# Moving the weight-norm sums earlier in each attention step: the order of the bank 7 work on TensorE and VectorE, and the semaphore waits around it

A Trainium2 kernel in raw Bass, reviewed for correctness before it was run.

## The reference

~~~python
import numpy as np
import jax
import jax.numpy as jnp
def _softmax(x, axis=-1):
    return jax.nn.softmax(x, axis=axis)
def _gelu(x):
    return jax.nn.gelu(x, approximate=True)
def _silu(x):
    return jax.nn.silu(x)
def _sigmoid(x):
    return jax.nn.sigmoid(x)
def _layernorm(x, axis=-1, eps=1e-05):
    m = jnp.mean(x, axis=axis, keepdims=True)
    v = jnp.var(x, axis=axis, keepdims=True)
    return (x - m) / jnp.sqrt(v + eps)
def _scatter_add(tgt, idx, src, axis=0):
    return tgt.at[idx].add(src)
def _segment_sum(src, seg, n):
    return jax.ops.segment_sum(src, seg, n)
kernel_name = 'mk_flamingo_gated_d1_seqx_r4_a3a7af'
def setup_inputs(seed: int=0):
    np.random.seed(seed)
    _w = jnp.asarray
    def _rec_inputs():
        import jax
        import jax.numpy as jnp
        _rk = jax.random.key(seed)
        x = 2.818e-05 + 1 * jax.random.normal(jax.random.fold_in(_rk, 1), (16, 256, 256), jnp.float32)
        _lenS = 256 - jax.random.randint(jax.random.fold_in(_rk, 7), (16,), 0, max(1, 256 // 4) + 1, jnp.int32)
        _lenS2 = 256 - jax.random.randint(jax.random.fold_in(_rk, 8), (16,), 0, max(1, 256 // 4) + 1, jnp.int32)
        _ctx_1024P = jax.random.normal(jax.random.fold_in(_rk, 11), (16, 16, 256), jnp.float32)
        _ctx_1024c = jax.random.dirichlet(jax.random.fold_in(_rk, 511), 0.3 * jnp.ones((16,), jnp.float32), (16, 256))
        _ctx_1024t = jnp.einsum('bsk,bkd->bsd', _ctx_1024c, _ctx_1024P)
        _ctx_1024t = _ctx_1024t * jax.lax.rsqrt(jnp.mean(jnp.square(_ctx_1024t)) + 1e-12) * 0.953939
        ctx_1024 = 7.22013e-05 + 1.00017 * (_ctx_1024t + 0.3 * jax.random.normal(jax.random.fold_in(_rk, 611), (16, 256, 256), jnp.float32))
        _g = jax.random.normal(jax.random.fold_in(_rk, 9001), (2, 1), jnp.float32)
        _g = jnp.sign(_g) * jnp.maximum(jnp.abs(_g), 1.0) + (_g == 0) * 1.0
        g_xattn = _g[0]
        g_ffn = _g[1]
        return (x, ctx_1024, g_xattn, g_ffn)
    x, ctx_1024, g_xattn, g_ffn = _rec_inputs()
    def _L0_xattn_setup():
        import jax, jax.numpy as jnp
        import numpy as np
        INPUT_SIZE = 256
        HIDDEN_SIZE = 256
        key = jax.random.key(seed)
        kq, kc, k1, k2, k3 = jax.random.split(key, 5)
        B, LQ, LC = (8, 256, 512)
        q = jax.random.normal(kq, (B, LQ, INPUT_SIZE), dtype=jnp.float32)
        c = jax.random.normal(kc, (B, LC, INPUT_SIZE), dtype=jnp.float32)
        s = 1.0 / np.sqrt(INPUT_SIZE)
        wq = jax.random.normal(k1, (INPUT_SIZE, HIDDEN_SIZE), dtype=jnp.float32) * s
        wk = jax.random.normal(k2, (INPUT_SIZE, HIDDEN_SIZE), dtype=jnp.float32) * s
        wv = jax.random.normal(k3, (INPUT_SIZE, HIDDEN_SIZE), dtype=jnp.float32) * s
        return {'q': q, 'c': c, 'wq': wq, 'wk': wk, 'wv': wv}
    _L0_xattn_all = _L0_xattn_setup()
    _L0_xattn_in = {k: v for k, v in _L0_xattn_all.items() if k in ('wq', 'wk', 'wv')}
    del _L0_xattn_all
    def _L0_ffn_setup():
        import jax, jax.numpy as jnp
        import numpy as np
        TOP_K = 2
        key = jax.random.key(seed)
        ks = jax.random.split(key, 5)
        B, S, D, H, E = (2, 512, 256, 704, 8)
        x = jax.random.normal(ks[0], (B, S, D), dtype=jnp.float32)
        Wg = jax.random.normal(ks[1], (E, D), dtype=jnp.float32) * 0.02
        W1 = jax.random.normal(ks[2], (E, H, D), dtype=jnp.float32) * 0.02
        W2 = jax.random.normal(ks[3], (E, H, D), dtype=jnp.float32) * 0.02
        W3 = jax.random.normal(ks[4], (E, D, H), dtype=jnp.float32) * 0.02
        return {'x': x, 'Wg': Wg, 'W1': W1, 'W2': W2, 'W3': W3}
    _L0_ffn_all = _L0_ffn_setup()
    _L0_ffn_in = {k: v for k, v in _L0_ffn_all.items() if k in ('Wg', 'W1', 'W2', 'W3')}
    del _L0_ffn_all
    return {'x': x, 'ctx_1024': ctx_1024, 'g_xattn': g_xattn, 'g_ffn': g_ffn, 'L0_xattn_wq': _L0_xattn_in['wq'], 'L0_xattn_wk': _L0_xattn_in['wk'], 'L0_xattn_wv': _L0_xattn_in['wv'], 'L0_ffn_Wg': _L0_ffn_in['Wg'], 'L0_ffn_W1': _L0_ffn_in['W1'], 'L0_ffn_W2': _L0_ffn_in['W2'], 'L0_ffn_W3': _L0_ffn_in['W3']}
def reference(x, ctx_1024, g_xattn, g_ffn, L0_xattn_wq, L0_xattn_wk, L0_xattn_wv, L0_ffn_Wg, L0_ffn_W1, L0_ffn_W2, L0_ffn_W3):
    import jax
    import jax.numpy as jnp
    def _L0_xattn_ref(q, c, wq, wk, wv):
        import jax, jax.numpy as jnp
        import numpy as np
        INPUT_SIZE = 256
        HIDDEN_SIZE = 256
        Q = jnp.einsum('bld,dh->blh', c, wq)
        K = jnp.einsum('bld,dh->blh', q, wk)
        V = jnp.einsum('bld,dh->blh', q, wv)
        attn = jnp.einsum('bch,bqh->bcq', Q, K)
        attn = jax.nn.softmax(attn, axis=2)
        out = jnp.einsum('bcq,bqh->bch', attn, V)
        return out
    def _L0_ffn_ref(x, Wg, W1, W2, W3):
        import jax, jax.numpy as jnp
        import numpy as np
        TOP_K = 2
        B, S, D = x.shape
        E = Wg.shape[0]
        xt = x.reshape(B * S, D)
        scores = xt @ Wg.T
        topk_scores, topk_idx = jax.lax.top_k(scores, TOP_K)
        gate = jax.nn.silu(jnp.einsum('td,ehd->teh', xt, W1))
        up = jnp.einsum('td,ehd->teh', xt, W2)
        y = jnp.einsum('teh,edh->ted', gate * up, W3)
        onehot = jax.nn.one_hot(topk_idx, E, dtype=x.dtype)
        w = jnp.einsum('tke,tk->te', onehot, topk_scores)
        out = jnp.einsum('te,ted->td', w, y)
        return out.reshape(B, S, D)
    x = x + jnp.tanh(g_xattn[0]) * _L0_xattn_ref(ctx_1024, _layernorm(x, axis=-1), L0_xattn_wq, L0_xattn_wk, L0_xattn_wv)
    x = x + jnp.tanh(g_ffn[0]) * _L0_ffn_ref(_layernorm(x, axis=-1), L0_ffn_Wg, L0_ffn_W1, L0_ffn_W2, L0_ffn_W3)
    return x
_drawn_inputs = setup_inputs
def setup_inputs(seed=0):
    import zlib
    import numpy as np
    out = dict(_drawn_inputs(seed))
    spreads = {}
    factors = {'L0_ffn_Wg': 5.229, 'L0_ffn_W1': 4.704, 'L0_ffn_W2': 4.632, 'L0_ffn_W3': 4.647}
    for name, (base, spread) in spreads.items():
        noise = np.random.default_rng([zlib.crc32(name.encode()), seed]).standard_normal(out[name].shape)
        drawn = base * np.exp(spread * noise) if base else spread * noise
        out[name] = jnp.asarray(drawn.astype(out[name].dtype))
    for name, factor in factors.items():
        out[name] = (out[name] * factor).astype(out[name].dtype)
    return out
~~~

## The kernel before

This version passed the check below.

Parts that the change does not touch are left out, as marked.

~~~python
from contextlib import ExitStack
import numpy as np
import concourse.bass as bass
from concourse import mybir
ALU = mybir.AluOpType
ACT = mybir.ActivationFunctionType
F32 = mybir.dt.float32
BF16 = mybir.dt.bfloat16
F16 = mybir.dt.float16
I32 = mybir.dt.int32
U32 = mybir.dt.uint32
AX_X = mybir.AxisListType.X
P = 128
EPS = 1e-5
TOP_K = 2
ONE = 1 << 23
XN_EXP = 11
def gated_cross_attention_and_experts(nc, x, ctxT, g_xattn, g_ffn, wqT, wkT, wv, WgT, W1T, W2T, W3T, out):
    B, S, D = x.shape
    E = WgT.shape[1]
    H = W3T.shape[0]
    T = B * S
    KD = D // P
    KT = S // P
    NT = T // P
    KF = H // P
    HL = H - KF * P
    KH = KF + 1
    KM = 2 * KF + 1
    HM = KF * P
    N2 = 2 * P
    HB = H // 2
    HEAD = 31
    ROW = D + 16
    W_AT, ID_AT = D, D + E
    RING = 10
    REGION = T + P
    MOE_TILES = (TOP_K * T + E * (P - 1)) // P
    BANK = 512
    ARENA = 6656
    COUNTED = 8
    COUNT_STEP = 13
    ROWS = 3
    PAIRS = 32
    SINGLES = MOE_TILES - 2 * PAIRS
    SLOTS = PAIRS + SINGLES
    EARLY = 8
    LATE_PAIRS = PAIRS - EARLY
    LATE = 2 * LATE_PAIRS + SINGLES
    AT_STEP = {2: 0, 3: 1, 5: 2, 6: 3, 8: 4, 9: 5, 11: 6, 12: 7, 14: 8, 15: 9}
    AT_PAIR = {0: 10, 1: 11, 2: 12, 3: 13, 4: 14, 5: 15}
    IN_STEPS = len(AT_STEP)
    STEP_OF = {m: n for n, m in AT_STEP.items()}
# ... lines 54 to 58 left out
    PARTS = [(0, 0), (1, 0), (0, 1)]
    CONSTS = 2
    UNROLL = 8
# ... lines 62 to 68 left out
    xs = nc.dram_tensor("rows_by_expert", (E * REGION, ROW), F32, kind="Internal").ap()
    with ExitStack() as ctx:
        def sb(name, shape, dt=F32):
            return ctx.enter_context(nc.sbuf_tensor(name, shape, dt))
        def sem(name):
            return ctx.enter_context(nc.semaphore(name))
        psum = ctx.enter_context(nc.psum_tensor("psum", [P, 8, BANK], F32))
        bank = [psum[:, i, :] for i in range(8)]
        arena = ctx.enter_context(nc.sbuf_tensor("arena", [P, ARENA], F32))
# ... lines 78 to 89 left out
        ssq = sb("ssq", [P, 2])
        halves = sb("halves", [P, 3, E], I32)
        w_scale = sb("w_scale", [P, 2], I32)
        w_unscale = sb("w_unscale", [P, 3, E], I32)
        wq_t = carve(5120, [KD, D])
# ... lines 95 to 204 left out
        s_ssq = sem("s_ssq")
        s_half = sem("s_half")
        s_scale = sem("s_scale")
        s_hi12 = sem("s_hi12")
        s_hi3 = sem("s_hi3")
# ... lines 210 to 245 left out
        s_rt = sem("s_rt")
        s_rcopy = sem("s_rcopy")
        s_top = sem("s_top")
        s_idx = sem("s_idx")
# ... lines 250 to 253 left out
        s_rank = sem("s_rank")
        s_place = sem("s_place")
        s_placed = sem("s_placed")
        s_slot = sem("s_slot")
        s_scat = [sem(f"s_scat{k}") for k in range(2)]
        s_cnt = sem("s_cnt")
        s_plan = sem("s_plan")
        s_pad_at = sem("s_pad_at")
        s_map = sem("s_map")
# ... lines 263 to 289 left out
        cnt_ps = bank[7][:, 128:128 + E]
        ssq_ps = bank[7][:, 192:194]
        wg_sum_ps = bank[6][:, 0:E]
        flat_ps = psum[:].rearrange("p a b -> p (a b)")
# ... lines 294 to 316 left out
        def wait_alone(eng, s, v):
# ... lines 318 to 321 left out
            elif v > 0:
                eng.wait_ge(s, v)
        def live(m):
            return 0 <= m < B
        def half_of(m):
            return STEP_OF[m] % 2 if m < IN_STEPS else m % 2
        def rstd_made(m):
            return STEP_OF[m] + 2 if m < IN_STEPS else STEP_OF[IN_STEPS - 1] + 2 + m - IN_STEPS + 1
        def alone(m):
            return m >= IN_STEPS or STEP_OF[m] - 1 not in AT_STEP
        def take_experts(eng, held, expert, i, n):
            eng.load(held[UNROLL - n:], e_i[0:1, bass.ds(i, n)])
# ... lines 334 to 353 left out
        def _(sp):
# ... lines 355 to 392 left out
            for m in range(B):
                if live(m + 4):
                    load_x(m + 4)
                if live(m + 2):
                    load_ctx(m + 2)
                    load_w12(m + 2)
                if m % 2 == 1 and live(m + 1):
                    load_w3((m + 1) // 2)
            sp.wait_ge(s_map, 1)
# ... lines 402 to 431 left out
        def _(pool):
# ... lines 433 to 456 left out
            def deviations(n):
                k = n % 2
                a, b = (0 if n in AT_STEP else KT), (2 * KT if live(n + 1) else KT)
                if n in AT_STEP:
                    pool.wait_ge(s_mv2, AT_STEP[n] + 1)
                if live(n + 1):
                    pool.wait_ge(s_mv1, n + 2)
                    at_least(pool, s_exp, n)
                if n in AT_STEP:
                    at_least(pool, s_rcopy, AT_STEP[n] - (not alone(AT_STEP[n])))
                    ins = pool.tensor_scalar(var_eps[:, k, 0:KT], mv2[:, AT_STEP[n] % 2, :, 1], EPS, 2.0 ** (-2 * XN_EXP),
                                             ALU.add, ALU.mult)
                if live(n + 1):
                    ins = pool.tensor_scalar(var_eps[:, k, KT:2 * KT], mv1[:, 1 - k, :, 1], EPS, None, ALU.add)
                ins.then_inc(s_ve, 1)
                pool.wait_ge(s_ve, n + 2)
                pool.tensor_tensor(rstd[:, k, a:b], var_eps[:, k, a:b], neg_half[:, a:b], ALU.pow).then_inc(s_rstd, 1)
            def second_deviations(m):
                k = m % 2
                pool.wait_ge(s_mv2, m + 1)
                pool.wait_ge(s_rcopy, m - 1)
                pool.tensor_scalar(var_eps[:, k, 0:KT], mv2[:, k, :, 1], EPS, 2.0 ** (-2 * XN_EXP), ALU.add, ALU.mult).then_inc(s_ve, 1)
                pool.wait_ge(s_ve, rstd_made(m))
# ... lines 480 to 534 left out
        def _(act):
# ... lines 536 to 576 left out
            for n in range(-1, B):
                k, e = n % 2, n // 2
                if n == 0:
                    gates_of_branches()
                if live(n):
                    act.wait_ge(s_z, n + 1)
                    act.activation(z_s, z_ps, ACT.Copy).then_inc(s_z_copied, 1)
                    act.wait_ge(s_v, n + 1)
                    act.activation(v_s[:, k], v_ps, ACT.Copy, scale=tanh_g[:, 0:1]).then_inc(s_v_copied, 1)
                if n in AT_STEP:
                    copy_rows(AT_STEP[n])
                if live(n - 1):
                    copy_probs(n - 1)
                if n in AT_STEP:
                    norm_rows(AT_STEP[n])
                if live(n - 2):
                    store_rows(n - 2)
                if live(n):
                    act.wait_ge(s_scale, n + 1)
                    act.activation(w12[0][:, :, n * H:(n + 1) * H], w12_in[:, k], ACT.Copy,
                                   scale=w_scale[:, 0:1].bitcast(F32)).then_inc(s_hi12, 1)
                    exponents(n)
                if n == B - 1:
                    act.activation(silu_first[:], tanh_g[:], ACT.Silu)
                if live(n + 1):
                    act.wait_ge(s_t1, n + 2)
                    act.activation(x_t, t1_ps, ACT.Copy).then_inc(s_t1_copied, 1)
                if live(n) and k == 1:
                    act.activation(w3[0][:, :, e * D:(e + 1) * D], w3_in[:], ACT.Copy,
                                   scale=w_scale[:, 1:2].bitcast(F32)).then_inc(s_hi3, 1)
                if live(n + 1):
                    squares(n + 1)
            held = [act.alloc_register(f"expert_{u}") for u in range(UNROLL)]
# ... lines 610 to 646 left out
                if on(i - 2) and pair(i - 2):
                    copy_product(i - 2, (k4 - 2) % 4, 1)
                if at in AT_PAIR:
                    copy_rows(AT_PAIR[at], x10_ps)
                if on(i + 1):
                    copy_turned(i + 1, 1 - k)
                if on(i) and pair(i):
                    high(i, k)
                if at in AT_PAIR:
                    norm_rows(AT_PAIR[at])
                if at == 0:
                    store_rows(B - 2)
                    store_rows(B - 1)
                if on(i - 1):
                    copy_product(i - 1, (k4 - 1) % 4, 0)
                if on(i) and not pair(i):
                    high(i, k)
            act.wait_ge(s_unit, 1)
            act.wait_ge(s_map, 1)
            over_slots(act, moe_step, lambda i, n: take_experts(act, held, expert, i, n), lambda: act.wait_ge(s_map, 2))
        @block.tensor
        def _(pe):
            pe.wait_ge(s_wk, 16)
            pe.wait_ge(s_centred, 3)
            for i in range(KD):
                for h in range(KD):
                    ins = pe.matmul(z_ps[:, i, :], wk_t[:, h, i * P:(i + 1) * P], wq_t[:, h, :],
                                    start=(h == 0), stop=(h == KD - 1))
            ins.then_inc(s_qk, 1)
            pe.wait_ge(s_const, CONSTS)
            def turn(dst, src, rows, cols, ident=ident):
                for c in range(cols):
                    for t in range(rows):
                        ins = pe.transpose(dst[:, c, t * P:(t + 1) * P], src[:, t, c * P:(c + 1) * P], ident[:])
                return ins
            def product(dst, left, right):
                for t in range(2):
                    for c in range(2):
                        ins = pe.matmul(dst[:, t, :], left[:, c, t * P:(t + 1) * P], right[:, c, :],
                                        start=(c == 0), stop=(c == 1))
                return ins
            def turn_probs(m):
                pe.wait_ge(s_exp, m + 1)
                at_least(pe, s_pt_copied, m)
                turn(pt_ps, probs, KT, KT).then_inc(s_pt, 1)
            def rank(m):
                pe.wait_ge(s_rcopy, m + 1)
                pe.wait_ge(s_seen1, m + 1)
                pe.matmul(rank_ps, before[:], mask[:].rearrange("p t e -> p (t e)"), start=True, stop=False)
                pe.matmul(rank_ps, ones[:], seen[:, m % 2].rearrange("p t e -> p (t e)"),
                          start=False, stop=True).then_inc(s_rank, 1)
            def values(m):
                pe.wait_ge(s_pt_copied, m + 1)
                pe.wait_ge(s_v_copied, m + 1)
                at_least(pe, s_x2, m)
                product(o_ps, probs_t, v_s[:, m % 2]).then_inc(s_pv, 1)
            def turn_rows(m, to=t2_ps):
                pe.wait_ge(s_x2, m + 1)
                at_least(pe, s_t2_copied, m)
                turn(to, xa[:, x_at(m):x_at(m) + KT, :], KT, KD).then_inc(s_t2, 1)
            def router(m):
                pe.wait_ge(s_t2_copied, m + 1)
                at_least(pe, s_rcopy, m)
                at_least(pe, s_place, m - (not alone(m)))
                if m < IN_STEPS:
                    pe.wait_ge(s_half, STEP_OF[m])
                pe.wait_ge(s_wg, 1)
                for t in range(KT):
                    for c in range(KD):
                        ins = pe.matmul(rt_ps[:, t * E:(t + 1) * E], x2_t[:, c, t * P:(t + 1) * P], wg_c[:, c, :],
                                        start=(c == 0), stop=(c == KD - 1))
                ins.then_inc(s_rt, 1)
            def count(m):
                pe.wait_ge(s_seen, m)
                pe.matmul(cnt_ps, ones[:], seen[:, m % 2, 0, :], start=True, stop=True).then_inc(s_cnt, 1)
            def weight_sum(u):
                pe.wait_ge(s_sq, u + 1)
                at_least(pe, s_half, u)
                w = 1 + u % 2
                pe.matmul(ssq_ps[:, 0:w], ones_f[:], ssq[:, 0:w], start=True, stop=True).then_inc(s_ssq, 1)
            for n in range(-1, B):
                k = n % 2
                if live(n):
                    if n == 0:
                        pe.wait_ge(s_qk_copied, 1)
                    pe.wait_ge(s_ctx[k], 16 * (n // 2) + 16)
                    at_least(pe, s_z_copied, n)
                    product(z_ps, qk, ctx_s[:, k]).then_inc(s_z, 1)
                    at_least(pe, s_v_copied, n)
                    if n == 0:
                        pe.wait_ge(s_w, 32)
                    product(v_ps, ctx_s[:, k], wv_s).then_inc(s_v, 1)
                if n == 0:
                    for c in range(KD):
                        ins = pe.matmul(wg_sum_ps, ones_f[:], wg_s[:, c, :], start=(c == 0), stop=(c == KD - 1))
                    ins.then_inc(s_wg_sum, 1)
                if n in AT_STEP:
                    turn_rows(AT_STEP[n])
                if live(n - 1):
                    turn_probs(n - 1)
                if live(n):
                    pe.wait_ge(s_z_copied, n + 1)
                    pe.wait_ge(s_t1_copied, n + 1)
                    product(sc_ps, x_t, z_s).then_inc(s_sc, 1)
                if n in AT_STEP:
                    router(AT_STEP[n])
                if n == COUNT_STEP:
                    count(COUNTED)
                if n - 1 in AT_STEP:
                    rank(AT_STEP[n - 1])
                if live(n):
                    weight_sum(n)
                if live(n - 1):
                    values(n - 1)
                if live(n + 1):
                    m = n + 1
                    pe.wait_ge(s_x[m % RING], 16 * (m // RING) + 16)
                    at_least(pe, s_t1_copied, m)
                    turn(t1_ps, xa[:, x_at(m):x_at(m) + KT, :], KT, KD).then_inc(s_t1, 1)
            pe.wait_ge(s_lo12, 2 * E)
            pe.wait_ge(s_map, 1)
            def to_hidden(chunks, e, k):
                for j in chunks:
                    for q, w_part in enumerate((0, 1)):
                        for c in range(KD):
                            for x_part in range(2 - w_part):
                                ins = pe.matmul(flat_ps[:, j * N2:(j + 1) * N2], w12[w_part][:, c, bass.ds(e * (2 * H) + j * P, P)],
                                                xg_t[:, k, x_part, c, :], start=(q == 0 and c == 0 and x_part == 0),
                                                stop=(q == 1 and c == KD - 1))
                return ins
            def to_hidden_rows(dst, at, n, e, k):
                for q, (x_part, w_part) in enumerate(PARTS):
                    for c in range(KD):
                        ins = pe.matmul(dst, xg_t[:, k, x_part, c, 0:P], w12[w_part][:, c, bass.ds(e * (2 * H) + at, n)],
                                        start=(q == 0 and c == 0), stop=(q == len(PARTS) - 1 and c == KD - 1))
                return ins
            def turn_gathered(i, j, k):
                pe.wait_ge(s_row[k], landed(i, j))
                for half in range(2 if pair(i) else 1):
                    for h in range(2):
                        for c in range(KD):
                            at = h * (D // 2) + c * (P // 2)
                            ins = pe.transpose(xt_ps[:, h, c, half * P:(half + 1) * P],
                                               xg[:, k, half, at:at + P // 2].bitcast(F16), ident16[:])
                ins.then_inc(s_xt, 1)
            def turn_hidden(i):
                pe.wait_ge(s_hmul, i + 1)
                for c in range(KH):
                    at = P + c * P if c < KF else 0
                    ins = pe.transpose(ht_ps[:, c * P:(c + 1) * P], hid[:, at:at + P], ident[:])
                ins.then_inc(s_ht, 1)
            def to_output(i, k4, h, e):
                n = N2 if pair(i) else P
                t, _, t8 = tiles(i, k4)[h]
                pe.wait_ge(s_lo, i + 1)
                at_least(pe, s_y_copied, t)
                parts = [(c, 0, c) for c in range(KH)] + [(c, 1, c) for c in range(KH)] + [(KH + c, 0, c) for c in range(KF)]
                for q, (c, w_part, r) in enumerate(parts):
                    ins = pe.matmul(y_ps[t8 % 2], hid_p[k4 % 2][:, c * n + h * P:c * n + (h + 1) * P],
                                    w3[w_part][:, r, bass.ds(e * D, D)], start=(q == 0), stop=(q == len(parts) - 1))
                ins.then_inc(s_y, 1)
            held = [pe.alloc_register(f"expert_{u}") for u in range(UNROLL)]
            earlier = [pe.alloc_register(f"expert_before_{u}") for u in range(2)]
            expert = {}
            for u in range(2):
                pe.reg_mov(held[UNROLL - 2 + u], 0)
            def take(i, n):
                for u in range(2):
                    pe.reg_mov(earlier[u], held[UNROLL - 2 + u])
                    expert[u - 2] = pe.snap(earlier[u], min_val=0, max_val=E - 1)
                take_experts(pe, held, expert, i, n)
            def moe_step(i, j, k4, u, on):
                k = k4 % 2
                at = i if isinstance(i, int) else None
                if on(i):
                    if at == 0:
                        turn_probs(B - 1)
# ... lines 824 to 838 left out
                    if at is not None and at - 1 in AT_PAIR:
                        rank(AT_PAIR[at - 1])
                        if AT_PAIR[at - 1] == B - 1:
                            count(B)
                if on(i - 2) and pair(i - 2):
                    to_output(i - 2, (k4 - 2) % 4, 1, expert[u - 2])
                if on(i):
                    at_least(pe, s_hmul, i)
                    if at == 0:
                        to_hidden(range(KH, KM - 1), expert[u], k)
                        pe.wait_ge(s_x2, B)
                        to_hidden(range(KM - 1, KM), expert[u], k).then_inc(s_u, 1)
                        rank(IN_STEPS - 1)
                    elif pair(i):
                        to_hidden(range(KH, KM), expert[u], k).then_inc(s_u, 1)
# ... lines 854 to 875 left out
        def _(dve):
            dve.wait_ge(s_const, CONSTS)
            def scales(half_exp, ssq_at, scale_at, s_h, s_s, n):
                dve.tensor_scalar(half_exp, ssq_at.bitcast(I32), 24, None, ALU.logical_shift_right).then_inc(s_h, 1)
                dve.wait_ge(s_h, n + 1)
                dve.tensor_scalar(scale_at, half_exp, -float(ONE), 203.0 * ONE, ALU.mult, ALU.add).then_inc(s_s, 1)
            def unscale(dst, half_exp, less):
                return dve.tensor_scalar(dst, half_exp, float(ONE), float((51 - less) * ONE), ALU.mult, ALU.add)
            def centre_router():
                dve.wait_ge(s_wg_sum, 1)
# ... lines 886 to 889 left out
            def lo12(u):
                e, k = u // 2, u % 2
                dve.wait_ge(s_hi12, u + 1)
                for c in range(KD):
                    ins = dve.scalar_tensor_tensor(out=w12[1][:, c, u * H:(u + 1) * H], in0=w12_in[:, k, c],
                                                   scalar=w_scale[:, 0:1].bitcast(F32), in1=w12[0][:, c, u * H:(u + 1) * H],
                                                   op0=ALU.mult, op1=ALU.subtract)
                ins.then_inc(s_lo12, 1)
            def lo3(e):
                dve.wait_ge(s_hi3, e + 1)
                dve.scalar_tensor_tensor(out=w3[1][:, :, e * D:(e + 1) * D], in0=w3_in[:], scalar=w_scale[:, 1:2].bitcast(F32),
                                         in1=w3[0][:, :, e * D:(e + 1) * D], op0=ALU.mult, op1=ALU.subtract).then_inc(s_lo3, 1)
            def centre():
# ... lines 903 to 934 left out
            def slots(m):
                k = m % 2
                dve.wait_ge(s_rank, m + 1)
                dve.tensor_tensor(place[:], rank_ps.rearrange("p (t e) -> p t e", t=KT),
                                  region_of[:].unsqueeze(1).to_broadcast([P, KT, E]), ALU.add).then_inc(s_place, 1)
                dve.wait_ge(s_place, m + 1)
                dve.tensor_tensor(placed[:], hot[:], place[:].unsqueeze(2).to_broadcast([P, KT, TOP_K, E]),
                                  ALU.mult).then_inc(s_placed, 1)
# ... lines 943 to 973 left out
            def choose(m):
# ... lines 975 to 994 left out
                for t in range(KT):
                    ins = dve.scalar_tensor_tensor(out=xn2r[:, m % ROWS, t, W_AT:W_AT + E], in0=rt_ps[:, t * E:(t + 1) * E],
                                                   scalar=rstd[:, half_of(m), t:t + 1], in1=mask[:, t, :], op0=ALU.mult, op1=ALU.mult)
                ins.then_inc(s_rcopy, 1)
                dve.wait_ge(s_seen1, m + 1)
                dve.tensor_tensor(seen[:, 1 - k, 0, :], seen[:, k, 1, :], mask[:, 1, :], ALU.add).then_inc(s_seen, 1)
            def units():
                dve.wait_ge(s_half, B)
                dve.wait_ge(s_tanh, 1)
                unscale(w_unscale[:, 0:2, :], halves[:, 0:2, :], XN_EXP)
                unscale(w_unscale[:, 2, :], halves[:, 2, :], XN_EXP)
                dve.tensor_scalar(h_unit[:, 0, :], halves[:, 0, :], -float(ONE), float((203 - HEAD) * ONE), ALU.mult, ALU.add)
                link(dve.tensor_scalar(h_unit[:, 1, :], halves[:, 0, :], float(ONE), float((51 + HEAD) * ONE), ALU.mult, ALU.add))
                link(dve.tensor_tensor(unscale_y[:], w_unscale[:, 1, :].bitcast(F32), w_unscale[:, 2, :].bitcast(F32), ALU.mult))
                dve.scalar_tensor_tensor(out=unscale_y[:], in0=unscale_y[:], scalar=tanh_g[:, 1:2], in1=h_unit[:, 1, :].bitcast(F32),
                                         op0=ALU.mult, op1=ALU.mult).then_inc(s_unit, 1)
            plan = [0]
            def link(ins):
                plan[0] += 1
                ins.then_inc(s_plan, 1)
                dve.wait_ge(s_plan, plan[0])
            def full_pairs():
                plan[0] += 1
                dve.wait_ge(s_plan, plan[0])
                link(dve.tensor_scalar(ntile[:], cnt_i[:], N2.bit_length() - 1, None, ALU.logical_shift_right))
                dve.tensor_scalar(begin[:, 0:E], ntile[:], -float(N2), float(REGION), ALU.mult, ALU.add)
# ... lines 1021 to 1030 left out
                early_rows = row_i[:, 0:2 * EARLY].rearrange("p (n h) -> p n h", h=2)
                dve.tensor_copy(early_rows[:, :, 0], early_row)
                dve.tensor_scalar(early_rows[:, :, 1], early_row, float(P), None, ALU.add).then_inc(s_map, 1)
                link(dve.tensor_tensor(done[:], ends[:, 0:E], ntile[:], ALU.subtract))
                dve.tensor_scalar(done[:], done[:], float(EARLY), None, ALU.min)
                link(dve.tensor_scalar(ends[:, 0:E], ends[:, 0:E], float(EARLY), None, ALU.min))
                link(dve.tensor_tensor(done[:], ends[:, 0:E], done[:], ALU.subtract))
            def pads():
                dve.tensor_tensor(pad_f[:], cnt_ps[0:1], region_of[0:1, :], ALU.add)
                link(dve.tensor_scalar(cnt_i[:], cnt_ps[0:1], float(P - 1), None, ALU.add))
                dve.tensor_copy(pad_i[:], pad_f[:]).then_inc(s_pad_at, 1)
                link(dve.tensor_scalar(ntile[:], cnt_i[:], P.bit_length() - 1, None, ALU.logical_shift_right))
                dve.tensor_scalar(late_half, iota_t[:], 1, None, ALU.logical_shift_right)
                link(dve.scalar_tensor_tensor(out=left[:], in0=done[:], scalar=-2.0, in1=ntile[:], op0=ALU.mult, op1=ALU.add))
                dve.tensor_scalar(late_slot, late_half, float(LATE_PAIRS), None, ALU.min)
                dve.scalar_tensor_tensor(out=late_odd, in0=late_half[:, 0:2 * LATE_PAIRS], scalar=-2.0, in1=iota_t[:, 0:2 * LATE_PAIRS],
                                         op0=ALU.mult, op1=ALU.add)
                link(dve.tensor_scalar(half_of_left[:], left[:], 1, None, ALU.logical_shift_right))
                link(dve.tensor_scalar(length[:, 0:E], half_of_left[:], 2.0, None, ALU.mult))
                link(dve.tensor_tensor(length[:, E:2 * E], left[:], length[:, 0:E], ALU.subtract))
            def other_slots():
                dve.scalar_tensor_tensor(out=begin[:, 0:E], in0=done[:], scalar=float(N2), in1=region_of[0:1, :], op0=ALU.mult, op1=ALU.add)
                for g in range(2):
                    ins = dve.tensor_tensor(late_upto[:, g * E:(g + 1) * E, :], upto[0:1],
                                            length[:, g * E:(g + 1) * E].unsqueeze(1).to_broadcast([1, E, E]), ALU.mult)
                link(ins)
                dve.scalar_tensor_tensor(out=begin[:, E:2 * E], in0=length[:, 0:E], scalar=float(P), in1=begin[:, 0:E],
                                         op0=ALU.mult, op1=ALU.add)
                link(dve.tensor_reduce(ends[:], late_upto, AX_X, ALU.add))
                dve.tensor_tensor(gap[:, 0:2 * E - 1], begin[:, 1:2 * E], begin[:, 0:2 * E - 1], ALU.subtract)
                dve.tensor_scalar(real_pairs[:], ends[:, E - 1:E], 0.5, None, ALU.mult)
                link(dve.tensor_scalar(ends[:, E:2 * E], ends[:, E:2 * E], ends[:, E - 1:E], None, ALU.add))
                link(dve.scalar_tensor_tensor(out=gap[:, 0:2 * E - 1], in0=length[:, 0:2 * E - 1], scalar=-float(P), in1=gap[:, 0:2 * E - 1],
                                              op0=ALU.mult, op1=ALU.add))
                dve.tensor_scalar(late_over, late_slot, real_pairs[:, 0:1], 0.0, ALU.subtract, ALU.max)
                link(dve.scalar_tensor_tensor(out=late_odd, in0=late_slot[:, 0:2 * LATE_PAIRS], scalar=real_pairs[:, 0:1], in1=late_odd,
                                              op0=ALU.is_ge, op1=ALU.mult))
                link(dve.tensor_tensor(late_at, iota_t[:], late_over, ALU.subtract))
                link(dve.scalar_tensor_tensor(out=late_at[:, 0:2 * LATE_PAIRS], in0=late_odd, scalar=float(2 * LATE),
                                              in1=late_at[:, 0:2 * LATE_PAIRS], op0=ALU.mult, op1=ALU.add))
                link(dve.tensor_tensor(late_past, ends[:].unsqueeze(1).to_broadcast([1, LATE, 2 * E]),
                                       late_at.unsqueeze(2).to_broadcast([1, LATE, 2 * E]), ALU.is_le))
                link(dve.tensor_reduce(late_e, late_past, AX_X, ALU.add))
                link(dve.tensor_tensor(late_past, late_past, gap[:].unsqueeze(1).to_broadcast([1, LATE, 2 * E]), ALU.mult))
                dve.tensor_scalar(late_over, late_e, float(E), float(E), ALU.is_ge, ALU.mult)
                link(dve.tensor_reduce(late_row, late_past, AX_X, ALU.add))
                dve.tensor_tensor(late_e, late_e, late_over, ALU.subtract)
                link(dve.scalar_tensor_tensor(out=late_row, in0=late_at, scalar=float(P), in1=late_row, op0=ALU.mult, op1=ALU.add))
                dve.tensor_scalar(e_i[:, EARLY:PAIRS], late_e[:, 0:2 * LATE_PAIRS].rearrange("p (n h) -> p n h", h=2)[:, :, 0],
                                  float(E - 1), None, ALU.min)
                dve.tensor_scalar(e_i[:, PAIRS:SLOTS], late_e[:, 2 * LATE_PAIRS:LATE], float(E - 1), None, ALU.min)
                dve.tensor_scalar(row_i[:, 2 * EARLY:MOE_TILES], late_row, begin[:, 0:1], pad_f[:, E - 1:E], ALU.add, ALU.min).then_inc(s_map, 1)
            centre()
            for n in range(-2, B):
                k, e = n % 2, n // 2
                if n == 0:
                    centre_router()
                if n - 1 in AT_STEP:
                    choose(AT_STEP[n - 1])
                if live(n + 2):
                    first_moments(n + 2)
                if n in AT_STEP:
                    high_rows(AT_STEP[n])
                if live(n):
                    dve.wait_ge(s_ssq, n + 1)
                if n == COUNT_STEP:
                    dve.wait_ge(s_cnt, 1)
                    dve.tensor_scalar(cnt_i[:], cnt_ps[0:1], 0.0, None, ALU.add).then_inc(s_plan, 1)
                if n - 1 in AT_STEP:
                    slots(AT_STEP[n - 1])
                if live(n):
                    half_exp = halves[:, k:1 + 2 * k, e]
                    scales(half_exp, ssq_ps[:, 0:1 + k], w_scale[:, 0:1 + k], s_half, s_scale, n)
                    maxima(n)
                if n == COUNT_STEP:
                    full_pairs()
                if n == B - 1:
                    lo12(n)
                if live(n - 1):
                    residual(n - 1)
                if n + 1 in AT_STEP:
                    second_moments(AT_STEP[n + 1])
                if live(n) and n < B - 1:
                    lo12(n)
                    if k == 1:
                        lo3(e)
            second_moments(IN_STEPS)
            units()
            lo3(E - 1)
            choose(IN_STEPS - 1)
            held = [dve.alloc_register(f"expert_{u}") for u in range(UNROLL)]
            expert = {}
            def weights_and_rows(i, j, k4, e):
                ts = tiles(i, k4)
                k, n, at = k4 % 2, len(ts), ts[0][2]
                dve.wait_ge(s_row[k], landed(i, j))
                if not (isinstance(i, int) and i < 4):
                    dve.wait_ge(s_y_copied, ts[-1][0] - 7)
                dve.tensor_scalar(wsum[:, at:at + n].unsqueeze(2), meta[:, k, 0:n, bass.ds(e, 1)], unscale_y[:, bass.ds(e, 1)], None,
                                  ALU.mult).then_inc(s_wsum, 1)
                if not (isinstance(i, int) and i < 4):
                    for t, half, t8 in ts:
                        dve.wait_ge(s_add[t8 % 2], 16 * (half - 3))
                dve.tensor_copy(id_s[:, at:at + n].unsqueeze(2), meta[:, k, 0:n, E:E + 1].bitcast(I32)).then_inc(s_id, 1)
            def mixed(i, e):
                dve.wait_ge(s_silu, i + 1)
                at_least(dve, s_lo, i)
                dve.scalar_tensor_tensor(out=hid[HL:P, KF * N2:KH * N2], in0=ul_ps, scalar=h_unit[HL:P, 0, bass.ds(e, 1)].bitcast(F32),
                                         in1=act_g[HL:P, KF * N2:KH * N2], op0=ALU.mult, op1=ALU.mult).then_inc(s_h5, 1)
            def combined(i, e):
                dve.wait_ge(s_u, i + 1)
                if pair(i):
                    dve.scalar_tensor_tensor(out=hid[:, 0:KF * N2], in0=u_ps, scalar=h_unit[:, 0, bass.ds(e, 1)].bitcast(F32),
                                             in1=act_g[:, 0:KF * N2], op0=ALU.mult, op1=ALU.mult).then_inc(s_hmul, 1)
                else:
                    dve.wait_ge(s_silu, i + 1)
                    at_least(dve, s_lo, i)
                    if i == PAIRS:
                        dve.memset(hid[:, 0:HL], 0.0)
                    dve.scalar_tensor_tensor(out=hid[:, HL:HL + H].rearrange("p (b h) -> p b h", b=2), in0=u1_ps,
                                             scalar=h_unit[:, 0, bass.ds(e, 1)].bitcast(F32),
                                             in1=act_g[:, 0:H].rearrange("p (b h) -> p b h", b=2),
                                             op0=ALU.mult, op1=ALU.mult).then_inc(s_hmul, 1)
            def low(i, k):
                n = N2 if pair(i) else P
                full = hid if pair(i) else ht_ps
                dve.wait_ge(s_hi, i + 1)
                dve.tensor_tensor(hid_p[k][0:HL, KF * n:KH * n], full[HL:P, KF * n:KH * n], hid_p[k][HL:P, KF * n:KH * n], ALU.subtract)
                dve.tensor_tensor(hid_p[k][:, KH * n:KM * n], full[:, 0:KF * n], hid_p[k][:, 0:KF * n], ALU.subtract).then_inc(s_lo, 1)
            def moe_step(i, j, k4, u, on):
                k = k4 % 2
                at = i if isinstance(i, int) else None
                chosen = at is not None and at - 1 in AT_PAIR
                if chosen:
                    choose(AT_PAIR[at - 1])
                if on(i):
                    if pair(i):
                        mixed(i, expert[u])
# ... lines 1169 to 1189 left out
def kernel(x, ctx_1024, g_xattn, g_ffn, L0_xattn_wq, L0_xattn_wk, L0_xattn_wv, L0_ffn_Wg, L0_ffn_W1, L0_ffn_W2, L0_ffn_W3):
# ... lines 1191 to 1208 left out
    for name, a in laid.items():
        a = np.ascontiguousarray(a)
        arrays[f"in_{name}"] = a
        args.append(nc.dram_tensor(f"in_{name}", a.shape, mybir.dt.from_np(a.dtype), kind="ExternalInput").ap())
    args.append(nc.dram_tensor("out_0", (x.shape[0] * x.shape[1] + P, x.shape[2]), F32, kind="ExternalOutput").ap())
# ... lines 1214 to 1217 left out
~~~

## The change

The expert weights' power-of-two scale should be ready earlier in each step, so that ScalarE and VectorE can start splitting `w12` sooner. `weight_sum(n)` is therefore issued before the score product, and `scales(n)` runs on VectorE directly after the `s_ssq` wait, ahead of `slots` and the count read. Because the small PSUM results are now produced in another order, `weight_sum` gains waits on `s_rcopy`, `s_place` and `s_plan`. `router` waits for one more `s_half`, and `count` moves behind `rank`.

~~~diff
--- before.py
+++ after.py
@@ -708,9 +708,9 @@
                 pe.wait_ge(s_t2_copied, m + 1)
                 at_least(pe, s_rcopy, m)
                 at_least(pe, s_place, m - (not alone(m)))
                 if m < IN_STEPS:
-                    pe.wait_ge(s_half, STEP_OF[m])
+                    pe.wait_ge(s_half, STEP_OF[m] + 1)
                 pe.wait_ge(s_wg, 1)
                 for t in range(KT):
                     for c in range(KD):
                         ins = pe.matmul(rt_ps[:, t * E:(t + 1) * E], x2_t[:, c, t * P:(t + 1) * P], wg_c[:, c, :],
@@ -721,8 +721,14 @@
                 pe.matmul(cnt_ps, ones[:], seen[:, m % 2, 0, :], start=True, stop=True).then_inc(s_cnt, 1)
             def weight_sum(u):
                 pe.wait_ge(s_sq, u + 1)
                 at_least(pe, s_half, u)
+                if u - 1 in AT_STEP:
+                    pe.wait_ge(s_rcopy, AT_STEP[u - 1] + 1)
+                if u - 2 in AT_STEP:
+                    pe.wait_ge(s_place, AT_STEP[u - 2] + 1)
+                if u == COUNT_STEP + 1:
+                    pe.wait_ge(s_plan, 1)
                 w = 1 + u % 2
                 pe.matmul(ssq_ps[:, 0:w], ones_f[:], ssq[:, 0:w], start=True, stop=True).then_inc(s_ssq, 1)
             for n in range(-1, B):
                 k = n % 2
@@ -744,19 +750,18 @@
                     turn_rows(AT_STEP[n])
                 if live(n - 1):
                     turn_probs(n - 1)
                 if live(n):
+                    weight_sum(n)
                     pe.wait_ge(s_z_copied, n + 1)
                     pe.wait_ge(s_t1_copied, n + 1)
                     product(sc_ps, x_t, z_s).then_inc(s_sc, 1)
                 if n in AT_STEP:
                     router(AT_STEP[n])
+                if n - 1 in AT_STEP:
+                    rank(AT_STEP[n - 1])
                 if n == COUNT_STEP:
                     count(COUNTED)
-                if n - 1 in AT_STEP:
-                    rank(AT_STEP[n - 1])
-                if live(n):
-                    weight_sum(n)
                 if live(n - 1):
                     values(n - 1)
                 if live(n + 1):
                     m = n + 1
@@ -1092,16 +1097,16 @@
                 if n in AT_STEP:
                     high_rows(AT_STEP[n])
                 if live(n):
                     dve.wait_ge(s_ssq, n + 1)
+                    half_exp = halves[:, k:1 + 2 * k, e]
+                    scales(half_exp, ssq_ps[:, 0:1 + k], w_scale[:, 0:1 + k], s_half, s_scale, n)
                 if n == COUNT_STEP:
                     dve.wait_ge(s_cnt, 1)
                     dve.tensor_scalar(cnt_i[:], cnt_ps[0:1], 0.0, None, ALU.add).then_inc(s_plan, 1)
                 if n - 1 in AT_STEP:
                     slots(AT_STEP[n - 1])
                 if live(n):
-                    half_exp = halves[:, k:1 + 2 * k, e]
-                    scales(half_exp, ssq_ps[:, 0:1 + k], w_scale[:, 0:1 + k], s_half, s_scale, n)
                     maxima(n)
                 if n == COUNT_STEP:
                     full_pairs()
                 if n == B - 1:
~~~

## The check

The check is the build for the chip, then a run in the instruction-level simulator with its race detector on. The run must end, and the outputs must be finite and agree with the reference within bounds. The ways it can end:

A. it passes
B. a data race: two accesses to the same memory (SBUF, PSUM or DRAM) that nothing orders, a PSUM bank conflict among them
C. a semaphore race: a wait that different increments can meet, or an increment or clear that is not ordered with a wait and can change what the wait sees
D. deadlock or hang: instructions wait on each other for ever, whether the build finds the cycle, the simulator stops, or the run times out
E. NaN or inf turns up in an output or on the way
F. wrong values: finite, but they differ from the reference by more than the check allows
G. a read of memory that was never written or still holds another tile's data, or an access out of bounds
H. the build refuses the kernel: no space, an operand or instruction that the hardware rules do not allow, or a check of the builder such as low-precision accumulation
I. the chip stops the program with an error

## The review, before the run

**Bank 7 is the main risk.** `cnt_ps = bank[7][:, 128:128 + E]` and `ssq_ps = bank[7][:, 192:194]` are visibly in one bank. `rt_ps` and `rank_ps` are defined in lines not shown. The new `s_rcopy` and `s_place` waits in `weight_sum`, and the old `s_half` and `s_place` waits in `router`, only make sense if they share it. The Trainium skill's PSUM page says a TensorE write and a VectorE read of one bank and quadrant collide even at disjoint columns. Each such pair therefore needs an order.

In the old order, every PE write of step n to this bank preceded `s_ssq` n+1, and VectorE read what step n wrote only after that. `weight_sum` closed the step. Now it opens the step, so each later PE write must be ordered after the `scales(n)` read.

**Pairs that hold:**
- `weight_sum(u)` against `choose(AT_STEP[u-1])`: the `s_rcopy` wait.
- `weight_sum(u)` against `slots(AT_STEP[u-2])`: the `s_place` wait. `s_half` no longer implies `slots`.
- `weight_sum(u)` against `scales(u-1)`: `at_least(pe, s_half, u)`.
- `weight_sum(14)` against the count read: `s_plan` 1, which is the first increment of that semaphore.
- `router` at step n against `scales(n)`: `STEP_OF[m] + 1` equals n+1.
- `rank` at steps 3, 6, 9, 12 and 15: it follows a router in the same PE step and inherits that wait.
- Count read against `rank(7)`: `count` now follows `rank`, and VectorE waits on `s_cnt`.

**Pairs that do not hold.** Steps 4, 7, 10 and 13 have n-1 in `AT_STEP` but n not in it, so `rank` runs with no router before it.

At n=4 PE issues `weight_sum(4)`, waits `s_z_copied` 5 and `s_t1_copied` 5, issues the score product, then runs `rank(1)`. `rank(1)` waits `s_rcopy` 2 and `s_seen1` 2. `choose(1)` must satisfy both before its own last instruction, and it precedes `scales(4)` in VectorE order. The two copies come from ScalarE and depend on nothing as late as `scales(4)`. No wait says that `dve.tensor_scalar(half_exp, ssq_at.bitcast(I32), 24, ...)` has finished reading.

Step 13 shows the same fault with both addresses visible. After `weight_sum(13)`, `count(8)` waits only `pe.wait_ge(s_seen, m)` with m=8. That increment ends `choose(7)`, before `first_moments(15)` and `scales(13)`. PE can write columns 128..135 of bank 7 on all 128 partitions while VectorE reads columns 192..193. `s_half` >= 14 would order them, and PE does not wait for it until step 14.

Timing does not close this either. VectorE still has `first_moments(n+2)` to run before the read, while PE needs only one small matmul and the score product.

**Deadlock.** The router now needs `scales(n)`, which follows `high_rows(AT_STEP[n])`. The inputs of that routine should come from work issued earlier. `slots` needs `rank`, which needs the router, which needs `scales`, which now precedes `slots`. At step 13 `scales`, `rank`, `count`, count read and `slots` form a chain. No cycle found.

**Buffers and values.**
- `w_scale` is rewritten by `scales(n)` only after `lo12(n-1)`, which itself waited for `s_hi12`. `lo3` does the same for the second column.
- `halves` indices are unchanged.
- Each accumulation group on bank 7 is closed before the next `start=True`, so cleared bits cost nothing.
- Arithmetic, shapes and dtypes are untouched.
- After the loop, `rank(9)` and `router(10)` wait for `choose(9)`, which follows `scales(15)`.

The place to trust least is `rank` and `count` in steps without a router. The remaining doubt is whether the detector orders by bank or by address only. The old waits were plainly written for bank order.

Chances: A 0.11, B 0.81, C 0.01, D 0.03, E 0.01, F 0.01, G 0.005, H 0.005, I 0.01.

Forecast: B.

## The result

The version failed with a data race.

~~~text
PsumBankConflict: PSUM bank conflict (core 0): DVE READ(psum) and the earlier PE WRITE(psum) both use PSUM bank 7, partitions 0-31, and nothing orders them: the earlier instruction is PE instruction #139 and engine DVE is only synchronized with PE instructions through #133. Two engines may not access one 2048-byte PSUM bank within the same 32-partition quadrant at the same time, reads included and whether or not their bytes overlap (here partitions 0-127 on PE and 0-127 on DVE): the bank is one single-ported RAM per partition and the hardware does not arbitrate. On trn2 the NEFF runs to completion and NRT reports TRAINIUM_NC_ERROR_TYPE_PSUM_COLLISION (NRT_EXEC_COMPLETED_WITH_ERR, code 1004), a colliding read can return corrupted data and a colliding Activation or DVE write is mostly dropped; measured for every pairing of a PE write, an Activation read or write and a DVE read or write in one block, clean across quadrants and across banks. Order the two with a semaphore wait, or put them on different banks. (neuron-cc's scheduler fences such pairs, in a pass concourse does not run; Tile serializes the accesses to each PSUM bank.)
Prior Instruction I-3260 :  PE Matmult out=[dt.float32@psum_set+3648:[[4096, 128], [1, 16]]] in=[dt.bfloat16@seen_set+16:[[32, 128], [1, 16]], dt.bfloat16@ones_set:[[128, 128], [1, 128]]] start_tensor_calc=False stop_tensor_calc=True tile_size=(128, 128) tile_position=(0, 0)  update:S[s_rank]++1
Current Instruction I-14100 : DVE TensorScalarPtr wait:S[s_ssq]>=5 out=[dt.int32@halves_set+2:[[24, 128], [8, 1]]] in=[dt.int32@psum_set+3776:[[4096, 128], [1, 1]], 24] op0=AluOpType.logical_shift_right reverse0=False op1=AluOpType.bypass reverse1=False apply_transpose=False is_tensor_scalar_addr=False is_scalar_tensor_tensor=False is_tensor_tensor_scan=False negate_second_output=False  update:S[s_half]++1
~~~

## The repair

A later version passed the same check. Against the failing version:

~~~diff
--- before.py
+++ after.py
@@ -751,18 +751,20 @@
                 if live(n - 1):
                     turn_probs(n - 1)
                 if live(n):
                     weight_sum(n)
                     pe.wait_ge(s_z_copied, n + 1)
                     pe.wait_ge(s_t1_copied, n + 1)
                     product(sc_ps, x_t, z_s).then_inc(s_sc, 1)
                 if n in AT_STEP:
                     router(AT_STEP[n])
+                if live(n):
+                    pe.wait_ge(s_half, n + 1)
                 if n - 1 in AT_STEP:
                     rank(AT_STEP[n - 1])
                 if n == COUNT_STEP:
                     count(COUNTED)
                 if live(n - 1):
                     values(n - 1)
                 if live(n + 1):
                     m = n + 1
                     pe.wait_ge(s_x[m % RING], 16 * (m // RING) + 16)
~~~

## Why

**The two instructions.** The PE write is the second matmul of `rank(1)`. Its output `psum_set+3648` is 7·512 + 64, so `rank_ps` occupies bank 7, columns 64 to 79. Its input `seen_set+16` is `seen[:, 1]`, which means an odd m.

The VectorE read is the first instruction of `scales` at n=4. It waits `s_ssq` >= 5, its input 3776 is 3584 + 192 (`ssq_ps`), and its output `halves_set+2` is column e = 4//2. The bytes are disjoint, but the bank and quadrants are shared.

**The tool's numbers count out exactly.** Counting only matmuls and transposes on PE from 1:

- The `wk_t`/`wq_t` product takes 4, and step -1 takes 4, giving 8.
- Steps 0 to 3 end at 27, 52, 85 and 120.
- In step 4, two products reach 128 and `turn_probs` 132.
- `weight_sum(4)` is #133, the score product #134 to #137, and `rank(1)` #138 and #139.

"only synchronized with PE instructions through #133" is therefore the `s_ssq` increment of `weight_sum(4)`. The rank write comes six instructions later.

**Why nothing orders them.** On PE, `rank(1)` waits `s_rcopy` and `s_seen1` at 2. On VectorE, `choose(1)` raises `s_rcopy` at the top of iteration 4, and PE's `s_seen1` wait is also met without `scales(4)`. `first_moments(6)` and then `scales(4)` follow. Once `weight_sum(4)` is issued, PE is free to write bank 7 as soon as those counts and the two score-product waits are met.

Step 4 is not in `AT_STEP`, so no `router` runs there, and its changed wait `STEP_OF[m] + 1` does not help `rank(1)`.

**Two moves make the fault together.**

- PE now issues `weight_sum(n)` before `rank`. Before the change it came after, so `s_ssq` n+1 covered the rank write.
- VectorE now runs `scales(n)` before `slots`. Before the change `slots` came first, and its `dve.wait_ge(s_rank, m + 1)` also put the rank write ahead of the `ssq_ps` read.

**The repair.** One wait, `pe.wait_ge(s_half, n + 1)`, stands before `rank` and `count`. `s_half` is raised by the instruction that reads `ssq_ps`. The second instruction of `scales` reads only `half_exp`, in SBUF. At n+1 that read is therefore done, and the `rank` and `count` writes that follow on PE are ordered behind it. This is a real order, so it cures the fault and does not merely silence the check. The whole repair is that line and its guard.

The wait decides something in steps 4, 7, 10 and 13, where `rank` runs without a router. In step 13 it also covers `count(8)`. In router steps it repeats what `router` already waited for, and in steps 0 and 1 no `rank` or `count` follows it. It closes no cycle: `scales(n)` needs `weight_sum(n)`, which is earlier on PE, and the repaired version passed.

**Not settled.** The run stopped at step 4, so the conflicts at steps 7, 10 and 13 follow from the code alone. A narrower wait, only in steps without a router, was not run.

## On a chip

Yes, if the two accesses coincide in time: the Trainium skill's page "PSUM — Partial Sum Buffer" says the hardware does not arbitrate a TensorE write against a VectorE read of one bank and quadrant, even at disjoint columns. The run then ends with status 1004 and the read can return wrong data, here the weights' sum of squares from which the scale is made. No chip run of this kernel is shown, so how often they would coincide is open.

## The review in hindsight

The forecast was right, and so was the place. The deciding step was to list the steps with n-1 in `AT_STEP` but n not in it ("Steps 4, 7, 10 and 13") and to see that `rank` runs there with no router before it. Working n=4 through gave the very pair that the tool reported. It also inferred from the waits that `rank_ps` lies in bank 7, which the tool's address confirms.

There is one gap. The review lays the fault to PE's order and the missing `s_half` wait. It does not say that moving `scales` ahead of `slots` removed the other order, the `s_rank` wait inside `slots`. It also calls step 13 "the same fault"; that follows from the code, but no run reached it.

## What to carry to other kernels

When a small PSUM result is moved earlier in a step, list every other user of its bank, not only of its columns, and find the semaphore that orders each pair of accesses on different engines, write before read and read before write alike. A wait placed inside one conditional routine adds no order in the trips in which that routine does not run, so enumerate the trips where its neighbours run without it. Moving a reader ahead of a routine also takes away the waits inside that routine, which may have been the only order.
